# A change to a kernel

A Trainium2 kernel in raw Bass. Each change is traced through the code before it is run; then its result is given, and at the end why.

## The inputs

From the reference program:

~~~python
kernel_name = 'mk_recurrent_d1_jaxref_r4_a24a5a'
_drawn_inputs = setup_inputs
def setup_inputs(seed: int=0):
    np.random.seed(seed)
    _w = jnp.asarray
    def _L0_attn_setup():
        import jax, jax.numpy as jnp
        import numpy as np
        B, S, D, H = (4, 1024, 256, 16)
        DH = D // H
        key = jax.random.key(seed)
        ks = jax.random.split(key, 6)
        std = 0.02
        return {'hidden_states': jax.random.normal(ks[0], (B, S, D), jnp.float32), 'Wq': jax.random.normal(ks[1], (D, D), jnp.float32) * std, 'bq': jnp.zeros((D,), jnp.float32), 'Wqa': jax.random.normal(ks[2], (D, H), jnp.float32) * std, 'bqa': jnp.zeros((H,), jnp.float32), 'Wk': jax.random.normal(ks[3], (D, D), jnp.float32) * std, 'bk': jnp.zeros((D,), jnp.float32), 'Wka': jax.random.normal(ks[4], (D, H), jnp.float32) * std, 'bka': jnp.zeros((H,), jnp.float32), 'Wt': jax.random.normal(ks[5], (D, D), jnp.float32) * std, 'bt': jnp.zeros((D,), jnp.float32)}
    _L0_attn_in = _L0_attn_setup()
    def _L0_ffn_setup():
        import jax, jax.numpy as jnp
        import numpy as np
        B, S, H, F, E, K = (2, 256, 256, 512, 8, 2)
        key = jax.random.key(seed)
        ks = jax.random.split(key, 5)
        scale_h = 1.0 / np.sqrt(H)
        scale_f = 1.0 / np.sqrt(F)
        return {'inputs': jax.random.normal(ks[0], (B, S, H), dtype=jnp.float32), 'router_w': jax.random.normal(ks[1], (H, E), dtype=jnp.float32) * scale_h, 'w1': jax.random.normal(ks[2], (E, H, F), dtype=jnp.float32) * scale_h, 'w3': jax.random.normal(ks[3], (E, H, F), dtype=jnp.float32) * scale_h, 'w2': jax.random.normal(ks[4], (E, F, H), dtype=jnp.float32) * scale_f}
    _L0_ffn_in = _L0_ffn_setup()
    _d = {'L0_attn_hidden_states': _L0_attn_in['hidden_states'], 'L0_attn_Wq': _L0_attn_in['Wq'], 'L0_attn_bq': _L0_attn_in['bq'], 'L0_attn_Wqa': _L0_attn_in['Wqa'], 'L0_attn_bqa': _L0_attn_in['bqa'], 'L0_attn_Wk': _L0_attn_in['Wk'], 'L0_attn_bk': _L0_attn_in['bk'], 'L0_attn_Wka': _L0_attn_in['Wka'], 'L0_attn_bka': _L0_attn_in['bka'], 'L0_attn_Wt': _L0_attn_in['Wt'], 'L0_attn_bt': _L0_attn_in['bt'], 'L0_ffn_router_w': _L0_ffn_in['router_w'], 'L0_ffn_w1': _L0_ffn_in['w1'], 'L0_ffn_w3': _L0_ffn_in['w3'], 'L0_ffn_w2': _L0_ffn_in['w2']}
    _x0 = _d['L0_attn_hidden_states']
    _d['L0_attn_hidden_states'] = jax.random.normal(jax.random.fold_in(jax.random.key(seed), 1), (8, 1024, 256), dtype=_x0.dtype)
    del _x0
    return _d
def setup_inputs(seed=0):
    import zlib
    import numpy as np
    out = dict(_drawn_inputs(seed))
    spreads = {'L0_attn_bq': (0.0, 0.362),
     'L0_attn_bqa': (0.0, 0.8),
     'L0_attn_bk': (0.0, 0.8),
     'L0_attn_bka': (0.0, 0.8),
     'L0_attn_bt': (0.0, 0.357)}
    factors = {'L0_attn_Wqa': 64.0, 'L0_attn_Wk': 24.831, 'L0_attn_Wka': 8.0, 'L0_attn_Wt': 8.0}
    for name, (base, spread) in spreads.items():
        noise = np.random.default_rng([zlib.crc32(name.encode()), seed]).standard_normal(out[name].shape)
        drawn = base * np.exp(spread * noise) if base else spread * noise
        out[name] = jnp.asarray(drawn.astype(out[name].dtype))
    for name, factor in factors.items():
        out[name] = (out[name] * factor).astype(out[name].dtype)
    return out
~~~

## The kernel

This version passes the check below. Parts that the changes do not touch are left out, as marked.

~~~python
import concourse.bass as bass
from concourse import mybir
from contextlib import ExitStack
def recurrent_attention_moe(
    nc: bass.Bass,
    x_in: bass.AP,
    Wq_in: bass.AP,
    bq_in: bass.AP,
    Wqa_in: bass.AP,
    bqa_in: bass.AP,
    Wk_in: bass.AP,
    bk_in: bass.AP,
# ... lines 13 to 21 left out
):
# ... lines 23 to 25 left out
    i32 = mybir.dt.int32
# ... lines 27 to 29 left out
    X = mybir.AxisListType.X
    ds = bass.ds
    P = 128
    B, S, D = x_in.shape
    H = bqa_in.shape[0]
    DH = D // H
    E, _, F = w1_in.shape
    T = B * S
    NT = T // P
    KC = D // P
    FC = F // P
    BT = 4
    NB = NT // BT
    GB = 4
    NG = B // GB
    BPG = NB // NG
    TPB = S // P
    HP = P // GB
    TS = 256
# ... lines 49 to 55 stand in the diff
    XSC_LOG = 10
    CH = KC * F
    assert CH == FC * D and NS % 2 == 1 and E == BPG
    NCH = 3 * E
    LOADS = 2 + 1 + 2 * KC + 2 + 2 * GB
    FAR = -3.0e38
# ... lines 62 to 68 stand in the diff
        at += sum(shares)
    assert at == NCH
# ... lines 71 to 78 left out
    with ctx:
        def sb(name, shape, dt):
            return ctx.enter_context(nc.sbuf_tensor(name, shape, dt))
        def sem(name):
            return ctx.enter_context(nc.semaphore(name))
        WR = sb("weights", [P, (NCH + 1) * 2 * CH], fp16)
        XX = sb("xn_both_ways", [P, 2 * BPG * BT * D], fp32)
        RA = sb("work", [P, RAW], fp32)
        AT = sb("attention_work", [P, 6 * D], fp32)
        Wq = sb("Wq", [P, KC, D], fp32)
        Wk = sb("Wk", [P, KC, D], fp32)
# ... lines 90 to 92 left out
        identh = sb("identh", [P, P], fp16)
        before = sb("before", [P, P], bf16)
        zerosh = sb("zerosh", [P, D], fp16)
        onesb = sb("onesb", [P, P], bf16)
        headmask = sb("headmask", [P, KC, HP], fp32)
        Wqa = sb("Wqa", [P, KC, HP], fp32)
        Wka = sb("Wka", [P, KC, HP], fp32)
        rw = sb("rw", [P, KC, E], fp32)
        bcol = sb("bcol", [P, 2, KC], fp32)
        sbias = sb("sbias", [P, 2], fp32)
# ... lines 103 to 109 left out
        imp = sb("imp", [P, 2, NT], fp32)
        woff = sb("woff", [P, NS], i32)
        rowoff = sb("rowoff", [P, NS], i32)
# ... lines 113 to 119 stand in the diff
                n *= s
            size = {fp16: 2, bf16: 2}.get(dt, 4)
            v = region[:, at:at + n * size // 4]
            if dt != fp32:
                v = v.bitcast(dt)
            if len(shape) == 1:
                return v
            names = "abcd"[:len(shape)]
            kw = {c: s for c, s in zip(names[1:], shape[1:])}
            return v.rearrange("p (" + " ".join(names) + ") -> p " + " ".join(names), **kw)
        def weight_view(chunk):
            return WR[:, (chunk + 1) * 2 * CH:(chunk + 2) * 2 * CH].bitcast(fp32)
        XN = view(XX, 0, [BPG * BT, D])
        XNf = view(XX, 0, [BPG * BT * D])
        XT = view(XX, BPG * BT * D, [BPG * BT * KC * P])
# ... lines 135 to 140 left out
        A = view(AT, S + D, [KC, P])
        pxT = view(AT, S + D, [KC, P])
        SQ = [view(AT, q * CH // 2, [CH], bf16) for q in range(2)]
        assert S == CH == 4 * D
# ... lines 145 to 158 stand in the diff
        meanvar = [view(RA, o + 2 * BW + 32 * q + 24, [BT, 2]) for q in range(2)]
        assert o + 2 * BW + 64 <= RAW
# ... lines 161 to 169 left out
        ot = oy + 2 * SUB * D
        YG = [[view(XX, (2 * q + c) * D, [D]) for c in range(2)] for q in range(TQ)]
        assert 2 * TQ * D <= 4 * D + 4 * TS
        XR = [view(XX, ot + q * D, [D]) for q in range(TQ)]
# ... lines 174 to 183 stand in the diff
        WTP = [view(XX, of + (B + 2 + 2 * q) * D, [KC, D]) for q in range(2)]
        brow = view(XX, of + (B + 6) * D, [2, D])
        bqrep = view(XX, of + (B + 8) * D, [KC, P])
# ... lines 187 to 206 stand in the diff
        s_cm = sem("constants_made")
        s_pc = sem("pool_chain")
        s_dc = sem("vector_chain")
# ... lines 210 to 212 left out
        s_x = [sem(f"x_loaded{q}") for q in range(2)]
# ... lines 214 to 219 left out
        s_xsfree = sem("xn_halves_free")
        s_tr = sem("xn_transposed")
        s_xtb = sem("xnT_block_ready")
        s_rt = sem("router_done")
# ... lines 224 to 241 left out
        s_nm = sem("weight_norms_done")
        s_nx = sem("weight_norm_max_ready")
# ... lines 244 to 246 left out
        s_choice = sem("choices_ready")
        s_rank = sem("ranks_done")
        s_slots = sem("slots_ready")
# ... lines 250 to 263 left out
        s_yb = sem("expert_out_copied")
        s_yst = sem("expert_out_stored")
        s_yfree = sem("expert_out_free")
# ... lines 267 to 272 left out
        s_fa = sem("first_expert_weighted")
        s_tg = [sem(f"tail_gathered{q}") for q in range(TQ)]
        s_tx = [sem(f"tail_x_loaded{q}") for q in range(TQ)]
# ... lines 276 to 278 left out
        s_f = sem("ffn_out_ready")
        s_sf = sem("gate_ready")
        s_o = sem("out_ready")
        s_ost = [sem(f"out_stored{q}") for q in range(TQ)]
        s_ofree = sem("out_free")
        block = ctx.enter_context(nc.Block())
        class Chain:
# ... lines 286 to 293 left out
            def leave(self, turns):
                assert self.n - self.at == self.steps, (self.n - self.at, self.steps)
# ... lines 296 to 315 stand in the diff
                sp.dma_start(rows(XN, m), rows(x_t, m + grp * BPG)).then_inc(s_x[q], 16)
            def store_block(i, grp, q, more):
                m = i * 2 + q
                sp.wait_ge(s_lo, m + (grp * BPG + 1))
# ... lines 320 to 332 stand in the diff
                if not first:
                    sp.wait_ge(s_sct[q], i * (2 * BT * 16))
# ... lines 335 to 340 stand in the diff
            with sp.Fori(0, BPG // 2 - 2) as i:
                for q in range(2):
                    load_halves(i + 1, q)
            sp.wait_ge(s_px, 2)
            load_block(0, 1, 0)
# ... lines 346 to 354 stand in the diff
                if e == E:
                    sp.wait_ge(s_zero, 16 * E)
# ... lines 357 to 365 stand in the diff
                sp.dma_start(brow[:, m, :], src.rearrange("(a n) -> a n", a=1).broadcast_to([P, D])
                             ).then_inc(s_tl, 16)
            sp.wait_ge(s_px, 2 * NG)
            sp.wait_ge(s_zero, 16 * (E + 1))
            for q in range(2):
                sp.wait_ge(s_sct[q], NB // 2 * (2 * BT * 16))
            def row_of(t):
                src = rowoff[0:1, t:t + 1] if isinstance(t, int) else rowoff[0:1, ds(t, 1)]
# ... lines 374 to 380 left out
            def store_tile(t, q):
                sp.wait_ge(s_yb, t + (1 + CREDIT))
                sp.dma_start(rows(y_t, t, SUB), YB[q]).then_inc(s_yst, 16)
                sp.wait_ge(s_yst, t * 16 + 16)
                sp.sem_inc(s_yfree, 1)
# ... lines 386 to 394 left out
            def load_tail(j, q):
                at = slice(j, j + 1) if isinstance(j, int) else ds(j, 1)
                sp.dma_start(XR[q], x_t[:, at, :]).then_inc(s_tx[q], 16)
# ... lines 398 to 404 stand in the diff
                load_tail(q, q)
            with sp.Fori(0, NT // TQ - 1) as i:
                for q in range(TQ):
# ... lines 408 to 410 left out
                    sp.sem_inc(s_ofree, 1)
            for q in range(TQ):
                store_tail(NT // TQ - 1, q)
            for q in range(TQ):
                sp.wait_ge(s_ost[q], NT // TQ * 16)
        @block.gpsimd
        def _(pool):
# ... lines 418 to 421 left out
            g.memset(sbias[:, :], 0.0).then_inc(s_cm, 1)
# ... lines 423 to 428 left out
            ch(g.affine_select(out=identf[:, :], in_=identf[:, :], compare_op=ALU.not_equal, fill=1.0,
                               base=0, pattern=[[-1, P]], channel_multiplier=1))
            g.tensor_copy(iotaE[:, :], itemp[:, 0:E])
# ... lines 432 to 438 stand in the diff
                               base=0, pattern=[[P, KC], [-DH, HP]], channel_multiplier=1))
            g.affine_select(out=headmask[:, :, :], in_=headmask[:, :, :], compare_op=ALU.is_ge, fill=0.0,
# ... lines 441 to 449 stand in the diff
                pool.wait_ge(s_scl[q], i * 16 + 16)
                pool.sem_inc(s_turn, 1)
                cols = gcol[:, q * BT:(q + 1) * BT, :]
                g.tensor_copy(cols, rowidx[:, ds(k * BT, BT), :]).then_inc(s_col, 1)
                pool.wait_ge(s_col, k + 1)
                pool.sem_inc(s_turn, 1)
                for u in range(BT):
                    for c in range(2):
                        pool.indirect_dma_start(
# ... lines 459 to 470 stand in the diff
                    j = i * TQ + q
                    pool.wait_ge(s_f, j + 1)
                    pool.sem_inc(s_turn, 1)
                    g.tensor_copy(gcol[:, q, :], rowidx[:, ds(j, 1), :]).then_inc(s_tc, 1)
# ... lines 475 to 482 left out
        def _(act):
            a = nc.scalar
            ch = Chain(act, s_ac)
            def load_expert(e, q):
                for m, src in enumerate((w1_in, w3_in, w2_in)):
                    of = src[e:e + 1] if isinstance(e, int) else src[ds(e, 1)]
                    of = of.rearrange("a (c p) n -> p (a c) n", p=P)
                    slot = e * 3 + (m + 1)
                    dst = (WR[:, slot * 2 * CH:(slot + 1) * 2 * CH] if isinstance(e, int) else
                           WR[:, ds(slot * (2 * CH), 2 * CH)]).bitcast(fp32)
                    act.dma_start(dst.rearrange("p (c n) -> p c n", c=of.shape[1]), of).then_inc(s_w[q], 16)
            load_expert(0, 0)
            load_expert(1, 1)
            for m, dst in enumerate((WqT, WkT)):
                act.wait_ge(s_wT, m + 1)
                a.copy(dst[:, :, :].rearrange("p c n -> p (c n)"), psTf[m][:, 0:KC * D]).then_inc(s_wTc, 1)
            def hi(c):
# ... lines 500 to 502 left out
                a.activation(WR[:, c * 2 * CH:c * 2 * CH + CH], weight_view(c), ACT.Copy,
                             scale=sc[:, k:k + 1]).then_inc(s_whi, 1)
            def attention(n, split, after_probs=lambda: None):
                act.wait_ge(s_A, n + 1)
                a.copy(A.rearrange("p c n -> p (c n)"), psX[:, 0:KC * P]).then_inc(s_Ac, 1)
                for c in split[0]:
                    hi(c)
                act.wait_ge(s_mx, n + 1)
                a.activation(PR, psS.rearrange("p b n -> p (b n)"), ACT.Exp,
                             bias=small[:, 4:5], scale=SCALE, accum_out=small[:, 5:6]).then_inc(s_ex, 1)
                after_probs()
                act.wait_ge(s_pt, n + 1)
                a.copy(PT, psT[0]).then_inc(s_ptc, 1)
                for c in split[1]:
                    hi(c)
                act.wait_ge(s_pxt, n + 1)
                a.copy(pxT.rearrange("p c n -> p (c n)"), psX[:, 256:256 + KC * P]).then_inc(s_pxtc, 1)
# ... lines 520 to 529 left out
            def block_steps(i, grp, q, prefetch=False, first=False, more=True):
                m = i * 2 + q
                n = m + grp * BPG
                def square(w):
# ... lines 534 to 537 left out
                    act.wait_ge(s_nm, m * 3 + (w + 1))
                    slot = m * 3 + (w + 1)
# ... lines 540 to 543 left out
                act.wait_ge(s_xsfree, n + 1)
                src = XN[:, m * BT:(m + 1) * BT, :] if isinstance(m, int) else XN[:, ds(m * BT, BT), :]
                a.activation(XS[q][:, :, 0, :], src, ACT.Copy, scale=XSC).then_inc(s_hi, 1)
# ... lines 547 to 555 left out
            def blocks(grp):
                for q in range(2):
                    block_steps(0, grp, q, prefetch=not grp, first=not q)
                with act.Fori(0, BPG // 2 - 2) as i:
                    for q in range(2):
                        block_steps(i + 1, grp, q, prefetch=not grp)
# ... lines 562 to 583 stand in the diff
                a.copy(XG[q].rearrange("p c k t -> p (c k t)"), psXG[:, q, :, :].rearrange("p c t -> p (c t)")
                       ).then_inc(s_xg, 1)
            def silu_hi(t, q):
                for h in range(2):
# ... lines 588 to 590 left out
                    a.activation(SG[:, 2 * h:2 * h + 2, :], PS[:, 2 * h:2 * h + 2, 0:TS], ACT.Silu,
                                 scale=sc[:, 2:3]).then_inc(s_sg, 1)
# ... lines 593 to 595 left out
            def copy_out(t, q):
                act.wait_ge(s_y, t + 1)
                act.wait_ge(s_yfree, t + 1)
                a.activation(YB[q].rearrange("p s d -> p (s d)"), psY[:, q, :, :].rearrange("p s d -> p (s d)"),
                             ACT.Copy, scale=sc[:, 7:8]).then_inc(s_yb, 1)
# ... lines 601 to 613 left out
            silu_hi(t + 1, 0)
            copy_out(t, 1)
# ... lines 616 to 643 stand in the diff
                k = 1 if c % 3 == 2 else 0
# ... lines 645 to 648 left out
            def attention(n, during_scores, during_sums):
# ... lines 650 to 652 left out
                else:
                    v.tensor_tensor(WA, wka4, pooled[:, 0, :, grp * GB:(grp + 1) * GB].rearrange("p c (b a) -> p c b a", a=1)
                                    .broadcast_to([P, KC, GB, HP]), ALU.mult).then_inc(s_wa, 1)
# ... lines 656 to 662 left out
                v.tensor_scalar(small[:, 4:5], small[:, 6:7], SCALE, None, ALU.mult).then_inc(s_mx, 1)
# ... lines 664 to 667 left out
                v.tensor_scalar(pxn, psX[:, 0:D], small[:, 5:6], None, ALU.mult).then_inc(s_pxn, 1)
                dve.wait_ge(s_pv, n + 1)
                pv = psTf[1][:, 0:KC * P].rearrange("p (c b h) -> p c b h", c=KC, b=GB)
                own = A.rearrange("p c (b h) -> p c b h", b=GB)
# ... lines 672 to 675 left out
                dst = pooled[:, k, :, grp * GB:(grp + 1) * GB]
# ... lines 677 to 688 left out
            def statistics(m, grp, q, nth):
# ... lines 690 to 698 left out
                v.tensor_scalar(small[:, 16 + 8 * q:16 + 8 * q + BT], meanvar[q][:, :, 1], EPS, None,
                                ALU.add).then_inc(s_var, 1)
            def norm(m, q, w):
                dve.wait_ge(s_nm, m * 3 + (w + 1 + CREDIT))
                dst = wmax[:, w, m:m + 1] if isinstance(m, int) else wmax[:, w, ds(m, 1)]
                v.reduce_max(dst, psNorm[(3 * q + w) % 2][:, 0:F if w < 2 else D], X).then_inc(s_nx, 1)
            def block_steps(i, grp, q, more=True, first=False):
# ... lines 706 to 725 left out
                src = XN[:, m * BT:(m + 1) * BT, :] if isinstance(m, int) else XN[:, ds(m * BT, BT), :]
                v.scalar_tensor_tensor(XS[q][:, :, 1, :], src, XSC, XS[q][:, :, 0, :],
# ... lines 728 to 734 stand in the diff
                with dve.Fori(0, BPG // 2 - 2) as i:
                    ch.enter(i, 2 * 6)
                    for q in range(2):
# ... lines 738 to 743 stand in the diff
                    norm(BPG - 1, 1, 2)
            blocks(0)
            dve.wait_ge(s_nx, 3 * E + CREDIT)
# ... lines 747 to 762 left out
            v.tensor_tensor(sc[:, 7:8], sc[:, 3:4], sc[:, 5:6], ALU.mult).then_inc(s_scale, 1)
            dve.wait_ge(s_scale, 1)
# ... lines 765 to 820 stand in the diff
                ones = small[:, 40:48]
                ch(v.scalar_tensor_tensor(n_t, iotaE[:, :], -float(RG), taken, ALU.mult, ALU.add))
                ch(v.tensor_scalar(small_i[:, 0:E], n_t, float(TS - 1), None, ALU.add))
                ch(v.tensor_scalar(small_i[:, 0:E], small_i[:, 0:E], TS.bit_length() - 1, None,
                                   ALU.logical_shift_right))
                ch(v.tensor_copy(n_t, small_i[:, 0:E]))
                ch(v.memset(ones, 1.0))
                ch(v.tensor_tensor_scan(ends, ones, n_t, 0.0, ALU.mult, ALU.add))
                ch(v.tensor_tensor(shift, ends, n_t, ALU.subtract))
                ch(v.tensor_scalar(shift, shift, float(TS), None, ALU.mult))
                ch(v.scalar_tensor_tensor(shift, iotaE[:, :], -float(RG), shift, ALU.mult, ALU.add))
                v.tensor_tensor(steps, shift[:, 1:E], shift[:, 0:E - 1], ALU.subtract)
                v.tensor_copy(zoff[:, 0:E], taken)
                v.tensor_scalar(zoff[:, E:E + 1], n_t[:, E - 1:E], float(TS), float((E - 1) * RG), ALU.mult, ALU.add)
                ch(v.tensor_scalar(tb[2], iotaT[:, :], ends[:, E - 1:E], float(TS), ALU.min, ALU.mult))
                ch(v.tensor_scalar(n_t, n_t, -float(TS), float(RG), ALU.mult, ALU.add))
                ch(v.tensor_scalar(tb[0], iotaT[:, :], ends[:, 0:1], None, ALU.is_ge))
                ch(v.scalar_tensor_tensor(tb[2], tb[0], n_t[:, 0:1], tb[2], ALU.mult, ALU.add))
                for e in range(1, E - 1):
                    ch(v.tensor_scalar(tb[1], iotaT[:, :], ends[:, e:e + 1], None, ALU.is_ge))
                    v.tensor_tensor(tb[0], tb[0], tb[1], ALU.add)
# ... lines 842 to 852 stand in the diff
            ch(v.tensor_tensor(brow[:, 0, :], brow[:, 0, :], brow[:, 1, :], ALU.add))
            for b in range(B + 1):
# ... lines 855 to 859 left out
                if b:
                    dve.wait_ge(s_eff, b)
                    v.tensor_tensor(WE[:, b - 1], psEff[(b - 1) % 2], Wq[:, :, :], ALU.add)
                    v.tensor_tensor(BE[:, b - 1, :], psBe[(b - 1) % 2], brow[:, 0, :], ALU.add).then_inc(s_we, 1)
# ... lines 864 to 872 left out
            for q in range(2):
                dve.wait_ge(s_sct[q], NB // 2 * (2 * BT * 16))
            v.tensor_copy(both, past.bitcast(u32)).then_inc(s_slots, 1)
            def hidden(t, q):
# ... lines 877 to 881 left out
                for h in range(2):
                    dve.wait_ge(s_hh, t * 2 + (h + 1))
                    v.tensor_tensor(HH[q][:, 1, 2 * h:2 * h + 2, :], SG[:, 2 * h:2 * h + 2, :],
                                    HH[q][:, 0, 2 * h:2 * h + 2, :], ALU.subtract).then_inc(s_hl, 1)
# ... lines 886 to 889 left out
            def batch(b):
                def ffn(u):
# ... lines 892 to 907 stand in the diff
                for u in range(1, TPB):
# ... lines 909 to 916 left out
        def _(pe):
            t_ = nc.tensor
            pe.wait_ge(s_cl, 16 * LOADS)
            pe.wait_ge(s_cm, 2)
# ... lines 921 to 926 left out
            def attention(n, after_scores=lambda: None):
# ... lines 928 to 978 left out
            def norms(m, q, ws):
                for w in ws:
# ... lines 981 to 983 left out
                    pe.wait_ge(s_nx, m * 3 + (w + 1))
# ... lines 985 to 987 left out
                    last.then_inc(s_nm, 1)
            def router(n, q):
                pe.wait_ge(s_xtb, n + 1)
                for u in range(BT):
                    j = n * BT + u
                    dst = psL[:, j, :] if isinstance(j, int) else psL[:, ds(j, 1), :]
# ... lines 994 to 999 stand in the diff
                    if not grp:
                        norms(n, q, (0,))
                    transpose(n, q)
                    if not grp:
                        norms(n, q, (1,))
                    if not first:
                        router(n - 1, 1 - q)
                    if not grp:
# ... lines 1008 to 1028 stand in the diff
            pe.wait_ge(s_bq, 1)
            for b in range(B):
# ... lines 1031 to 1045 left out
            def offset(t):
                src = woff[0:1, t:t + 1] if isinstance(t, int) else woff[0:1, ds(t, 1)]
# ... lines 1048 to 1071 left out
            def down(t, q):
                w = offset(t)
                pe.wait_ge(s_hl, t * 2 + 2)
                pe.wait_ge(s_yb, t + 1)
# ... lines 1076 to 1100 left out
            def batch(b):
                def turn(u):
                    q = u % TQ
# ... lines 1104 to 1114 stand in the diff
                        last = t_.matmul(psAtt[q], XC[q][:, kc, :], WE[:, ds(b, 1), kc, :],
                                         start=kc == 0, stop=kc == KC - 1)
# ... lines 1117 to 1143 left out
~~~

## The check

Each version is built for the chip and then run in the instruction-level simulator with its race detector on. The run must end, and the outputs must be finite and agree with the reference within bounds. A version can fail by a data race, a semaphore race, a deadlock, NaN or inf, wrong values, a read of memory that it has not written, or a refusal by the build. The simulator fills memory that was never written with NaN and refuses most reads of bytes that still belong to an earlier tile.

## Change 1, to the kernel above

~~~diff
--- before.py
+++ after.py
@@ -49,7 +49,9 @@
     SUB = TS // P
     NS = 2 * T // TS + E - 1
     RG = T + TS
-    NTG = NT // NG
+    NR = 2 * NG
+    BPR = NB // NR
+    NTR = NT // NR
     EPS = 1e-5
     SCALE = float(DH) ** -0.5
     XSC = 1024.0
@@ -62,7 +64,7 @@
     RAW = 6208
     CREDIT = 2
     TQ = 4
-    SHARES = ((2, 2), (3, 3), (1, 1), (6, 6))
+    SHARES = ((3, 3), (3, 3), (3, 3), (3, 3))
     SPLITS, at = [], 0
     for shares in SHARES:
         SPLITS.append([range(at, at + shares[0]), range(at + shares[0], at + sum(shares))])
@@ -113,7 +115,7 @@
         zoff = sb("zoff", [P, E + 1], i32)
         iotaT = sb("iotaT", [P, NS], fp32)
         iotaE = sb("iotaE", [P, E], fp32)
-        notfirst = sb("notfirst", [P, NTG], fp32)
+        notfirst = sb("notfirst", [P, NTR], fp32)
         def view(region, at, shape, dt=fp32):
             n = 1
             for s in shape:
@@ -145,14 +147,16 @@
         BW = BT * D
         XS = [view(RA, q * BW, [BT, 2, D], fp16) for q in range(2)]
         XTB = [view(RA, 2 * BW + q * BW, [BT, KC, P]) for q in range(2)]
-        EJ = E * NTG
-        r_ = [view(RA, n * EJ, [E, NTG]) for n in range(7)]
-        rf = [view(RA, n * EJ, [EJ]) for n in range(7)]
-        rc = [view(RA, 7 * EJ + n * NTG, [NTG]) for n in range(8)]
-        rci = [view(RA, 7 * EJ + 8 * NTG + n * NTG, [NTG], i32) for n in range(2)]
-        Mh = view(RA, 9 * EJ, [EJ], bf16)
-        tb = [view(RA, 10 * EJ + n * NS, [NS]) for n in range(4)]
-        assert 10 * NTG <= 2 * EJ and 10 * EJ + 4 * NS <= 4 * BW and 2 * EJ <= 512
+        EJ = E * NTR
+        IN_BLOCKS = NR - 2
+        at_routing = [AT if part == IN_BLOCKS else RA for part in range(NR)]
+        route = [([view(reg, n * EJ, [E, NTR]) for n in range(7)],
+                  [view(reg, n * EJ, [EJ]) for n in range(7)],
+                  [view(reg, 7 * EJ + n * NTR, [NTR]) for n in range(4)],
+                  [view(reg, 7 * EJ + (4 + n) * NTR, [NTR], i32) for n in range(2)],
+                  view(reg, 8 * EJ, [EJ], bf16)) for reg in at_routing]
+        tb = [view(RA, 9 * EJ + n * NS, [NS]) for n in range(3)]
+        assert 6 * NTR <= EJ and 9 * EJ + 3 * NS <= 4 * BW and 9 * EJ <= 6 * D and 2 * EJ <= 512
         o = 4 * BW
         SC = [view(RA, o + q * BW, [BT, 2 * D], fp16) for q in range(2)]
         stats = [view(RA, o + 2 * BW + 32 * q, [BT, 6]) for q in range(2)]
@@ -174,10 +178,8 @@
         XH = [view(XX, ot + (4 + q) * D, [2, KC, P], fp16) for q in range(TQ)]
         XHf = [view(XX, ot + (4 + q) * D, [2 * D], fp16) for q in range(TQ)]
         OB = [view(XX, ot + (8 + q) * D, [D]) for q in range(TQ)]
-        XC = [view(XX, ot + (12 + q) * D, [KC, P]) for q in range(2)]
-        FF = [view(XX, ot + (14 + q) * D, [D]) for q in range(2)]
-        SF = [view(XX, ot + (16 + q) * D, [D]) for q in range(2)]
-        of = ot + 18 * D
+        SF = [view(XX, ot + (12 + q) * D, [D]) for q in range(TQ)]
+        of = ot + 16 * D
         assert of >= BPG * BT * D
         BE = view(XX, of, [B, D])
         Wt = view(XX, of + B * D, [KC, D])
@@ -187,20 +189,24 @@
         assert of + (B + 9) * D <= 2 * BPG * BT * D
         WE = view(RA, 0, [B, KC, D])
         assert B * KC * D <= 4 * BW
+        XC = [view(RA, 4 * BW + q * D, [KC, P]) for q in range(TQ)]
+        FF = [view(RA, 4 * BW + (TQ + q) * D, [D]) for q in range(TQ)]
+        assert 2 * TQ * D <= 2 * BW
         PS = ctx.enter_context(nc.psum_tensor("PS", [P, 8, 512], fp32))
         psT = [PS[:, 2 * q:2 * q + 2, :].rearrange("p b (u t) -> p (b u) t", t=P) for q in range(2)]
         psTf = [PS[:, 2 * q:2 * q + 2, :].rearrange("p b n -> p (b n)") for q in range(2)]
         psS = PS[:, 4:6, :]
         psX = PS[:, 6, :]
         psL = PS[:, 7, :].rearrange("p (n e) -> p n e", e=E)
-        psRank = PS[:, 2, 0:EJ]
-        psCnt = PS[:, 2, EJ:2 * EJ]
+        bank = [6 if part == IN_BLOCKS else 2 for part in range(NR)]
+        psRank = [PS[:, n, 0:EJ] for n in bank]
+        psCnt = [PS[:, n, EJ:2 * EJ] for n in bank]
         psGU = [PS[:, f, :].rearrange("p (m t) -> p m t", m=2) for f in range(FC)]
         psXG = PS[:, 4:6, :].bitcast(fp16).rearrange("p b (c t) -> p b c t", t=TS)
         psY = PS[:, 6:8, :].rearrange("p b (s d) -> p b s d", d=D)
         psNorm = [PS[:, 4 + q, :] for q in range(2)]
-        psC = [PS[:, 4 + q, 0:D].rearrange("p (c t) -> p c t", c=KC) for q in range(2)]
-        psAtt = [PS[:, q, 0:D] for q in range(2)]
+        psC = [PS[:, 4 + q, 0:D].rearrange("p (c t) -> p c t", c=KC) for q in range(TQ)]
+        psAtt = [PS[:, q, 0:D] for q in range(TQ)]
         psEff = [PS[:, q, :].rearrange("p (c n) -> p c n", c=KC) for q in range(2)]
         psBe = [PS[:, 2 + q, 0:D] for q in range(2)]
         s_cl = sem("constants_loaded")
@@ -296,20 +302,21 @@
                 self.n, self.off = self.at + self.steps * turns, None
         @block.sync
         def _(sp):
-            for dst, src in ((Wq, Wq_in), (Wk, Wk_in)):
-                sp.dma_start(dst[:, :, :], src.rearrange("(c p) n -> p c n", p=P)).then_inc(s_cl, 16)
-            sp.dma_start(rw[:, :, :], router_in.rearrange("(c p) n -> p c n", p=P)).then_inc(s_cl, 16)
-            for m, src in enumerate((bq_in, bk_in)):
-                for c in range(KC):
-                    sp.dma_start(bcol[:, m, c:c + 1], src[c * P:(c + 1) * P].rearrange("(p a) -> p a", a=1)
-                                 ).then_inc(s_cl, 16)
-            sp.wait_ge(s_cm, 1)
-            for dst, src in ((Wqa, Wqa_in), (Wka, Wka_in)):
-                sp.dma_start(dst[:, :, 0:H], src.rearrange("(c p) n -> p c n", p=P)).then_inc(s_cl, 16)
-            for m, src in enumerate((bqa_in, bka_in)):
-                for b in range(GB):
-                    sp.dma_start(sbias[HP * b:HP * b + H, m:m + 1],
-                                 src.rearrange("(n a) -> n a", a=1)).then_inc(s_cl, 16)
+            def load_constants():
+                for dst, src in ((Wq, Wq_in), (Wk, Wk_in)):
+                    sp.dma_start(dst[:, :, :], src.rearrange("(c p) n -> p c n", p=P)).then_inc(s_cl, 16)
+                sp.dma_start(rw[:, :, :], router_in.rearrange("(c p) n -> p c n", p=P)).then_inc(s_cl, 16)
+                for m, src in enumerate((bq_in, bk_in)):
+                    for c in range(KC):
+                        sp.dma_start(bcol[:, m, c:c + 1], src[c * P:(c + 1) * P].rearrange("(p a) -> p a", a=1)
+                                     ).then_inc(s_cl, 16)
+                sp.wait_ge(s_cm, 1)
+                for dst, src in ((Wqa, Wqa_in), (Wka, Wka_in)):
+                    sp.dma_start(dst[:, :, 0:H], src.rearrange("(c p) n -> p c n", p=P)).then_inc(s_cl, 16)
+                for m, src in enumerate((bqa_in, bka_in)):
+                    for b in range(GB):
+                        sp.dma_start(sbias[HP * b:HP * b + H, m:m + 1],
+                                     src.rearrange("(n a) -> n a", a=1)).then_inc(s_cl, 16)
             def rows(ap, n, tiles=BT):
                 return ap[:, n * tiles:(n + 1) * tiles, :] if isinstance(n, int) else ap[:, ds(n * tiles, tiles), :]
             def load_block(m, grp, q):
@@ -320,13 +327,18 @@
                 sp.dma_start(rows(xs_t, m + grp * BPG), XS[q].rearrange("p u c d -> p u (c d)")
                              ).then_inc(s_xsst[q], 16)
                 if more:
-                    load_block(m + 2, grp, q)
+                    load_block(m + 3, grp, 1 - q)
                 sp.wait_ge(s_xsst[q], i * 16 + (grp * (BPG // 2) * 16 + 16))
                 sp.sem_inc(s_xsfree, 1)
-            def store_blocks(grp):
-                with sp.Fori(0, BPG // 2 - 1) as i:
+            def store_blocks(grp, before_last=lambda: None):
+                sp.wait_ge(s_x[0], grp * (BPG // 2) * 16 + 16)
+                load_block(2, grp, 0)
+                with sp.Fori(0, BPG // 2 - 2) as i:
                     for q in range(2):
                         store_block(i, grp, q, True)
+                store_block(BPG // 2 - 2, grp, 0, True)
+                store_block(BPG // 2 - 2, grp, 1, False)
+                before_last()
                 for q in range(2):
                     store_block(BPG // 2 - 1, grp, q, False)
             def load_halves(i, q, first=False):
@@ -335,6 +347,7 @@
                 sp.dma_start(SC[q], rows(xs_t, i * 2 + q)).then_inc(s_scl[q], 16)
             load_block(0, 0, 0)
             load_block(1, 0, 1)
+            load_constants()
             store_blocks(0)
             for q in range(2):
                 load_halves(0, q, True)
@@ -346,9 +359,13 @@
             load_block(1, 1, 1)
             for q in range(2):
                 load_halves(BPG // 2 - 1, q)
-            store_blocks(1)
-            for q in range(2):
-                load_halves(BPG // 2, q)
+            def load_first_part():
+                for q in range(2):
+                    load_halves(BPG // 2, q)
+            store_blocks(1, load_first_part)
+            with sp.Fori(0, BPR // 2) as i:
+                for q in range(2):
+                    load_halves(i + (BPG // 2 + 1), q)
             sp.wait_ge(s_tables, 1)
             zeros = zerosh[:, :].rearrange("p (s d) -> p s d", s=1).broadcast_to([P, SUB * 2, D])
             for e in range(E + 1):
@@ -357,9 +374,9 @@
                 row = sp.value_load(zoff[0:1, e:e + 1], min_val=0, max_val=E * RG - TS)
                 sp.dma_start(sorted_dram[ds(row, TS), :].rearrange("(p s) (c d) -> p (s c) d", p=P, d=D), zeros
                              ).then_inc(s_zero, 16)
-            with sp.Fori(0, BPG // 2 - 1) as i:
+            for i in range(BPG // 2 + 1 + BPR // 2, NB // 2):
                 for q in range(2):
-                    load_halves(i + (BPG // 2 + 1), q)
+                    load_halves(i, q)
             sp.wait_ge(s_sc, 2 * NG)
             sp.dma_start(Wt, Wt_in.rearrange("(c p) n -> p c n", p=P)).then_inc(s_tl, 16)
             for m, src in enumerate((bq_in, bt_in)):
@@ -398,7 +415,7 @@
                 sp.dma_start(XHf[q], xs_t[:, at, :]).then_inc(s_tx[q], 16)
             def store_tail(i, q):
                 j = i * TQ + q
-                sp.wait_ge(s_o, j + (1 + CREDIT))
+                sp.wait_ge(s_o, j + (1 + TQ))
                 at = slice(j, j + 1) if isinstance(j, int) else ds(j, 1)
                 sp.dma_start(out_t[:, at, :], OB[q]).then_inc(s_ost[q], 16)
             for q in range(TQ):
@@ -432,7 +449,7 @@
             g.tensor_copy(iotaT[:, :], itemp)
             ch(g.tensor_copy(identh[:, :], identf[:, :]))
             g.affine_select(out=notfirst[:, :], in_=notfirst[:, :], compare_op=ALU.not_equal, fill=0.0, base=0,
-                            pattern=[[1, NTG]], channel_multiplier=0)
+                            pattern=[[1, NTR]], channel_multiplier=0)
             ch(g.affine_select(out=before[:, :], in_=onesb[:, :], compare_op=ALU.is_gt, fill=0.0,
                                base=0, pattern=[[1, P]], channel_multiplier=-1))
             ch(g.affine_select(out=headmask[:, :, :], in_=headmask[:, :, :], compare_op=ALU.is_ge, fill=0.0,
@@ -441,9 +458,9 @@
                             base=DH - 1, pattern=[[-P, KC], [DH, HP]], channel_multiplier=-1
                             ).then_inc(s_cm, 1)
             pool.sem_inc(s_xsfree, CREDIT)
-            for s in (s_nm, s_nx, s_yb, s_yfree, s_o):
+            for s in (s_nm, s_nx, s_yb, s_yfree):
                 pool.sem_inc(s, CREDIT)
-            for s in (s_f, s_ofree):
+            for s in (s_f, s_ofree, s_o):
                 pool.sem_inc(s, TQ)
             def scatter(i, q):
                 k = i * 2 + q
@@ -459,12 +476,12 @@
                             out=sorted_dram, in_=SC[q][:, u, :], in_offset=None,
                             out_offset=bass.IndirectOffsetOnAxis(ap=gcol[:, q * BT + u, c:c + 1], axis=0)
                         ).then_inc(s_sct[q], 16)
-            for grp in range(NG):
-                pool.wait_ge(s_slots, grp + 1)
-                with pool.Fori(0, BPG // 2) as i:
+            for part in range(NR):
+                pool.wait_ge(s_slots, part + 1)
+                with pool.Fori(0, BPR // 2) as i:
                     for q in range(2):
-                        scatter(i + grp * (BPG // 2), q)
-            pool.wait_ge(s_slots, NG + 1)
+                        scatter(i + part * (BPR // 2), q)
+            pool.wait_ge(s_slots, NR + 1)
             pool.wait_ge(s_yst, NS * 16)
             with pool.Fori(0, NT // TQ) as i:
                 for q in range(TQ):
@@ -562,22 +579,22 @@
                 for q in range(2):
                     block_steps(BPG // 2 - 1, grp, q, more=not q)
                 keep(BPG - 1, grp, 1)
-            def choice_weights(grp):
-                act.wait_ge(s_choice, 2 * grp + 1)
-                a.activation(rc[4], rc[3], ACT.Exp).then_inc(s_choice, 1)
+            def choice_weights():
+                act.wait_ge(s_choice, NR)
+                a.activation(imp[:, 1, :], imp[:, 1, :], ACT.Exp).then_inc(s_choice, 1)
             act.preload_act_table(ACT.Sqrt)
             root(0, 0)
             blocks(0)
             act.preload_act_table(ACT.Exp)
             act.wait_ge(s_scale, 1)
-            attention(0, SPLITS[0], lambda: choice_weights(0))
+            attention(0, SPLITS[0])
             attention(1, SPLITS[1])
             act.preload_act_table(ACT.Sqrt)
             root(BPG, 0)
             blocks(1)
             act.preload_act_table(ACT.Exp)
-            attention(2, SPLITS[2], lambda: choice_weights(1))
-            attention(3, SPLITS[3])
+            attention(2, SPLITS[2])
+            attention(3, SPLITS[3], choice_weights)
             act.preload_act_table(ACT.Silu)
             def copy_gather(t, q):
                 act.wait_ge(s_xgt, t + 1)
@@ -616,28 +633,32 @@
             copy_out(t + 1, 0)
             def turn(j, q):
                 act.wait_ge(s_ct, j + 1)
-                a.activation(XC[q % 2].rearrange("p c t -> p (c t)"), psC[q % 2].rearrange("p c t -> p (c t)"),
+                a.activation(XC[q].rearrange("p c t -> p (c t)"), psC[q].rearrange("p c t -> p (c t)"),
                              ACT.Copy, scale=1.0 / XSC).then_inc(s_xc, 1)
-            def first_expert(j, i, q, free=True):
+            def first_expert(j, i, q):
                 act.wait_ge(s_tg[q], i * 32 + 32)
-                if free:
-                    act.wait_ge(s_sf, j - 1)
-                a.activation(FF[q % 2], YG[q][0], ACT.Copy, scale=imp[:, 0, ds(j, 1)]).then_inc(s_fa, 1)
+                w = imp[:, 0, j:j + 1] if isinstance(j, int) else imp[:, 0, ds(j, 1)]
+                a.activation(FF[q], YG[q][0], ACT.Copy, scale=w).then_inc(s_fa, 1)
             def gate(j, q):
                 act.wait_ge(s_f, j + (1 + TQ))
-                a.activation(SF[q % 2], FF[q % 2], ACT.Silu).then_inc(s_sf, 1)
-            with act.Fori(0, NT // TQ) as i:
+                a.activation(SF[q], FF[q], ACT.Silu).then_inc(s_sf, 1)
+            def step(i, q, more=True):
+                j = i * TQ + q
+                if more:
+                    turn(j + 1, (q + 1) % TQ)
+                    first_expert(j + 1, i + (q + 1) // TQ, (q + 1) % TQ)
+                gate(j, q)
+            turn(0, 0)
+            first_expert(0, 0, 0)
+            with act.Fori(0, NT // TQ - 1) as i:
                 for q in range(TQ):
-                    j = i * TQ + q
-                    turn(j, q)
-                    first_expert(j, i, q, free=False)
-                    gate(j, q)
+                    step(i, q)
+            for q in range(TQ):
+                step(NT // TQ - 1, q, more=q < TQ - 1)
         @block.vector
         def _(dve):
             v = nc.vector
             ch = Chain(dve, s_dc)
-            dve.wait_ge(s_cl, 16 * LOADS)
-            dve.wait_ge(s_cm, 2)
             wqa4 = Wqa[:, :, :].rearrange("p c (a h) -> p c a h", a=1).broadcast_to([P, KC, GB, HP])
             wka4 = Wka[:, :, :].rearrange("p c (a h) -> p c a h", a=1).broadcast_to([P, KC, GB, HP])
             def lo(c):
@@ -728,7 +749,7 @@
                                        ALU.mult, ALU.subtract).then_inc(s_lo, 1)
                 if not grp:
                     norm(m, q, 0)
-            def blocks(grp):
+            def blocks(grp, *between):
                 statistics(0, grp, 0, 0)
                 for q in range(2):
                     block_steps(0, grp, q, first=not q)
@@ -738,6 +759,8 @@
                         block_steps(i + 1, grp, q)
                 ch.leave(BPG // 2 - 2)
                 for q in range(2):
+                    if between:
+                        between[q]()
                     block_steps(BPG // 2 - 1, grp, q, more=not q)
                 if not grp:
                     norm(BPG - 1, 1, 1)
@@ -765,56 +788,59 @@
             def split(chunks):
                 for c in chunks:
                     lo(c)
-            L, eq, cand, oh1, oh2, cum, cnt = r_
-            slot = cand
             taken = small[:, 48:56]
             n_t = small[:, 56:64]
+            experts = iotaE[:, :].rearrange("p (e a) -> p e a", a=1).broadcast_to([P, E, NTR])
+            resets = notfirst[:, :].rearrange("p (a j) -> p a j", a=1).broadcast_to([P, E, NTR])
             def over_e(ap):
                 return ap.rearrange("p e j -> p j e")
-            experts = iotaE[:, :].rearrange("p (e a) -> p e a", a=1).broadcast_to([P, E, NTG])
-            resets = notfirst[:, :].rearrange("p (a j) -> p a j", a=1).broadcast_to([P, E, NTG])
             def each_e(ap):
-                return ap.rearrange("p (a j) -> p a j", a=1).broadcast_to([P, E, NTG])
-            def choose(top, oh):
-                ch(v.reduce_max(top, over_e(L), X))
-                ch(v.tensor_tensor(eq, L, each_e(top), ALU.is_equal))
-                ch(v.scalar_tensor_tensor(cand, eq, -float(E), experts, ALU.mult, ALU.add))
-                ch(v.tensor_reduce(rc[2], over_e(cand), X, ALU.min))
-                ch(v.tensor_scalar(rc[2], rc[2], float(E), None, ALU.add))
-                ch(v.tensor_tensor(oh, experts, each_e(rc[2]), ALU.is_equal))
-            def choices(grp):
-                dve.wait_ge(s_rt, BPG * (grp + 1))
-                dve.wait_ge(s_xsfree, BPG * (grp + 1) + CREDIT)
-                ch(v.tensor_copy(L, psL[:, grp * NTG:(grp + 1) * NTG, :].rearrange("p j e -> p e j")))
+                return ap.rearrange("p (a j) -> p a j", a=1).broadcast_to([P, E, NTR])
+            def choices(part):
+                (L, eq, cand, oh1, oh2, cum, cnt), rf, rc, rci, chosen = route[part]
+                own = slice(part * NTR, (part + 1) * NTR)
+                def choose(top, oh):
+                    ch(v.reduce_max(top, over_e(L), X))
+                    ch(v.tensor_tensor(eq, L, each_e(top), ALU.is_equal))
+                    ch(v.scalar_tensor_tensor(cand, eq, -float(E), experts, ALU.mult, ALU.add))
+                    ch(v.tensor_reduce(rc[2], over_e(cand), X, ALU.min))
+                    ch(v.tensor_scalar(rc[2], rc[2], float(E), None, ALU.add))
+                    ch(v.tensor_tensor(oh, experts, each_e(rc[2]), ALU.is_equal))
+                dve.wait_ge(s_rt, BPR * (part + 1))
+                if part != IN_BLOCKS:
+                    dve.wait_ge(s_xsfree, BPG * (part // 2 + 1) + CREDIT)
+                ch(v.tensor_copy(L, psL[:, own, :].rearrange("p j e -> p e j")))
                 choose(rc[0], oh1)
                 ch(v.scalar_tensor_tensor(L, oh1, FAR, L, ALU.mult, ALU.add))
                 choose(rc[1], oh2)
-                v.tensor_tensor(rc[3], rc[1], rc[0], ALU.subtract).then_inc(s_choice, 1)
-                v.tensor_tensor(Mh.rearrange("p (e j) -> p e j", e=E), oh1, oh2, ALU.add).then_inc(s_rank, 1)
-            def slots(grp):
-                own = slice(grp * NTG, (grp + 1) * NTG)
-                dve.wait_ge(s_rank, 2 * grp + 2)
+                v.tensor_tensor(imp[:, 1, own], rc[1], rc[0], ALU.subtract).then_inc(s_choice, 1)
+                v.tensor_tensor(chosen.rearrange("p (e j) -> p e j", e=E), oh1, oh2, ALU.add).then_inc(s_rank, 1)
+            def slots(part):
+                (L, eq, slot, oh1, oh2, cum, cnt), rf, rc, rci, chosen = route[part]
+                own = slice(part * NTR, (part + 1) * NTR)
+                dve.wait_ge(s_rank, 2 * part + 2)
                 v.tensor_copy(L, resets)
-                ch(v.tensor_copy(cnt, psCnt.rearrange("p (e j) -> p e j", e=E)))
+                ch(v.tensor_copy(cnt, psCnt[part].rearrange("p (e j) -> p e j", e=E)))
                 ch(v.tensor_tensor_scan(rf[5], rf[0], rf[6], 0.0, ALU.mult, ALU.add))
-                ch(v.tensor_copy(n_t, cum[:, :, NTG - 1]))
+                ch(v.tensor_copy(n_t, cum[:, :, NTR - 1]))
                 ch(v.tensor_tensor(cum, cum, cnt, ALU.subtract))
-                ch(v.tensor_tensor(slot, cum, psRank.rearrange("p (e j) -> p e j", e=E), ALU.add))
-                if not grp:
+                ch(v.tensor_tensor(slot, cum, psRank[part].rearrange("p (e j) -> p e j", e=E), ALU.add))
+                if not part:
                     ch(v.tensor_scalar(taken, iotaE[:, :], float(RG), None, ALU.mult))
-                ch(v.tensor_tensor(slot, slot, taken.rearrange("p (e a) -> p e a", a=1).broadcast_to([P, E, NTG]),
+                ch(v.tensor_tensor(slot, slot, taken.rearrange("p (e a) -> p e a", a=1).broadcast_to([P, E, NTR]),
                                    ALU.add))
                 for c, oh in enumerate((oh1, oh2)):
                     ch(v.tensor_tensor(eq, oh, slot, ALU.mult))
-                    ch(v.tensor_reduce(rc[6 + c], over_e(eq), X, ALU.add))
-                    ch(v.tensor_copy(rci[c], rc[6 + c]))
+                    ch(v.tensor_reduce(rc[c], over_e(eq), X, ALU.add))
+                    ch(v.tensor_copy(rci[c], rc[c]))
                     last = v.tensor_copy(rowidx[:, own, c], rci[c].bitcast(u32))
                 last.then_inc(s_slots, 1)
                 ch(v.tensor_tensor(taken, taken, n_t, ALU.add))
-                dve.wait_ge(s_choice, 2 * grp + 2)
-                ch(v.tensor_scalar(rc[5], rc[4], 1.0, None, ALU.add))
-                ch(v.reciprocal(imp[:, 0, own], rc[5]))
-                ch(v.tensor_tensor(imp[:, 1, own], imp[:, 0, own], rc[4], ALU.mult))
+            def choice_weights():
+                dve.wait_ge(s_choice, NR + 1)
+                ch(v.tensor_scalar(imp[:, 0, :], imp[:, 1, :], 1.0, None, ALU.add))
+                ch(v.reciprocal(imp[:, 0, :], imp[:, 0, :]))
+                ch(v.tensor_tensor(imp[:, 1, :], imp[:, 0, :], imp[:, 1, :], ALU.mult))
             def tables():
                 ends = small[:, 32:40]
                 shift, steps = small[:, 16:24], small[:, 24:24 + E - 1]
@@ -842,11 +868,14 @@
                     ch(v.scalar_tensor_tensor(tb[2], tb[1], n_t[:, e:e + 1], tb[2], ALU.mult, ALU.add))
                 v.tensor_scalar(woff[:, :], tb[0], float(3 * 2 * CH), None, ALU.mult)
                 v.tensor_copy(rowoff[:, :], tb[2]).then_inc(s_tables, 1)
+            dve.wait_ge(s_cl, 16 * LOADS)
+            dve.wait_ge(s_cm, 2)
             attention(0, lambda: (choices(0), split(SPLITS[0][0])), lambda: (slots(0), split(SPLITS[0][1])))
-            attention(1, lambda: split(SPLITS[1][0]), lambda: split(SPLITS[1][1]))
-            blocks(1)
-            attention(2, lambda: (choices(1), split(SPLITS[2][0])), lambda: (slots(1), tables(), split(SPLITS[2][1])))
-            attention(3, lambda: split(SPLITS[3][0]), lambda: split(SPLITS[3][1]))
+            attention(1, lambda: (choices(1), split(SPLITS[1][0])), lambda: (slots(1), split(SPLITS[1][1])))
+            blocks(1, lambda: choices(IN_BLOCKS), lambda: slots(IN_BLOCKS))
+            attention(2, lambda: (choices(NR - 1), split(SPLITS[2][0])),
+                      lambda: (slots(NR - 1), tables(), split(SPLITS[2][1])))
+            attention(3, lambda: split(SPLITS[3][0]), lambda: (choice_weights(), split(SPLITS[3][1])))
             dve.wait_ge(s_tl, 16 * 3)
             v.tensor_copy(bqrep, bcol[:, 0, :].rearrange("p (c a) -> p c a", a=1).broadcast_to([P, KC, P])
                           ).then_inc(s_bq, 1)
@@ -892,16 +921,16 @@
                     j = b * TPB + u
                     q = u % TQ
                     dve.wait_ge(s_fa, j + 1)
-                    v.scalar_tensor_tensor(FF[q % 2], YG[q][1], imp[:, 1, ds(j, 1)], FF[q % 2], ALU.mult, ALU.add
+                    v.scalar_tensor_tensor(FF[q], YG[q][1], imp[:, 1, ds(j, 1)], FF[q], ALU.mult, ALU.add
                                            ).then_inc(s_f, 1)
                 def result(u):
                     j = b * TPB + u
                     q = u % TQ
                     dve.wait_ge(s_s, j + 1)
                     dve.wait_ge(s_ofree, j + 1)
-                    ch(v.tensor_tensor(OB[q], psAtt[q % 2], BE[:, ds(b, 1), :].rearrange("p a n -> p (a n)"), ALU.add))
+                    ch(v.tensor_tensor(OB[q], psAtt[q], BE[:, ds(b, 1), :].rearrange("p a n -> p (a n)"), ALU.add))
                     dve.wait_ge(s_sf, j + 1)
-                    ch(v.tensor_tensor(OB[q], OB[q], SF[q % 2], ALU.mult))
+                    ch(v.tensor_tensor(OB[q], OB[q], SF[q], ALU.mult))
                     dve.wait_ge(s_tx[q], b * (32 * TPB // TQ) + (32 * (u // TQ) + 32))
                     v.tensor_tensor(OB[q], OB[q], XR[q], ALU.add).then_inc(s_o, 1)
                 ffn(0)
@@ -994,6 +1023,11 @@
                     for kc in range(KC):
                         last = t_.matmul(dst, XTB[q][:, u, kc, :], rw[:, kc, :], start=kc == 0, stop=kc == KC - 1)
                 last.then_inc(s_rt, 1)
+            def ranks(part):
+                chosen = route[part][4]
+                pe.wait_ge(s_rank, 2 * part + 1)
+                t_.matmul(psRank[part], before[:, :], chosen, start=True, stop=True)
+                t_.matmul(psCnt[part], onesb[:, :], chosen, start=True, stop=True).then_inc(s_rank, 1)
             def blocks(grp):
                 def step(i, q, first=False):
                     n = i * 2 + (q + grp * BPG)
@@ -1008,21 +1042,21 @@
                         norms(n, q, (2,))
                 step(0, 0, True)
                 step(0, 1)
-                with pe.Fori(0, BPG // 2 - 1) as i:
+                with pe.Fori(0, BPG // 2 - 2) as i:
                     for q in range(2):
                         step(i + 1, q)
+                step(BPG // 2 - 1, 0)
+                if grp == NG - 1:
+                    ranks(IN_BLOCKS)
+                step(BPG // 2 - 1, 1)
                 router((grp + 1) * BPG - 1, 1)
-            def ranks(grp):
-                pe.wait_ge(s_rank, 2 * grp + 1)
-                t_.matmul(psRank, before[:, :], Mh, start=True, stop=True)
-                t_.matmul(psCnt, onesb[:, :], Mh, start=True, stop=True).then_inc(s_rank, 1)
             blocks(0)
             attention(0, lambda: ranks(0))
             pe.wait_ge(s_pooled, 1)
-            attention(1)
+            attention(1, lambda: ranks(1))
             pe.wait_ge(s_pooled, 2)
             blocks(1)
-            attention(2, lambda: ranks(1))
+            attention(2, lambda: ranks(NR - 1))
             pe.wait_ge(s_pooled, 3)
             attention(3)
             pe.wait_ge(s_pooled, 4)
@@ -1104,11 +1138,11 @@
                     pe.wait_ge(s_tx[q], b * (32 * TPB // TQ) + (32 * (u // TQ) + 32))
                     for kc in range(KC):
                         for hl in range(2):
-                            last = t_.matmul(psC[q % 2][:, kc, :], XH[q][:, hl, kc, :], identh[:, :],
+                            last = t_.matmul(psC[q][:, kc, :], XH[q][:, hl, kc, :], identh[:, :],
                                              start=hl == 0, stop=hl == 1)
                     last.then_inc(s_ct, 1)
                 def product(u):
-                    q = u % 2
+                    q = u % TQ
                     pe.wait_ge(s_xc, b * TPB + (u + 1))
                     pe.wait_ge(s_o, b * TPB + (u + 1))
                     for kc in range(KC):
~~~

### Trace

1. Hunks in order.
- Constants: NR=4, BPR=4, NTR=16; SHARES becomes four (3,3).
- `notfirst` has 16 columns.
- Routing scratch is per part, in RA, or in AT for part 2; EJ=128.
- XC, FF, SF get four buffers; XC/FF move to RA.
- `psRank`/`psCnt` use bank 6 for part 2, else bank 2. `psC` uses banks 4-7, `psAtt` banks 0-3.
- SP: constants load after x blocks 0 and 1; x prefetch distance is 3; half loads are regrouped.
- Pool: `s_o` credit is 4; scatters run in four parts.
- ACT: one Exp over `imp[:, 1, :]`; the tail is software pipelined.
- DVE: the `s_cl`/`s_cm` waits move later; choices and slots have four parts, part 2 inside `blocks(1)`.
- PE: `ranks` per part, `psC[q]`, `psAtt[q]`.

2. Sizes. SHARES sums to 24 = NCH. Scratch: 7*128=896, four rc reach 960, two rci reach 992 (≤1024), and `chosen` spans 1024..1088. `tb` spans 1152..1365, below 4096. AT holds 1536 and 9*EJ=1152 fits. 2*EJ=256 columns fit a bank. XC/FF occupy RA 4096..6144, below RAW 6208, above WE (0..4096). `of` drops by 2*D; `ot` rests partly on left-out lines, so `assert of >= BPG * BT * D` cannot be fully checked.

3. x loads. Can two DMAs be in flight on one `s_x[q]`? Block 2 goes on `s_x[0]` only after `sp.wait_ge(s_x[0], grp * (BPG // 2) * 16 + 16)`. At m=0, `load_block(m + 3, grp, 1 - q)` puts block 3 on `s_x[1]`, which block 1 used. SP has waited for `s_lo` ≥ 1. DVE's `more` must act in the part of `block_steps` before the `s_lo` increment, since only `norm` follows it. That is where `statistics` of the next block, and its wait for block 1, would stand; those lines are left out. Middle trip m=3 loads block 6 on `s_x[0]`, after block 4. m=4 loads block 7; m=5,6,7 load none. Each semaphore gets four loads.

4. Half loads. Indices 0; 1,2; 3; 4 (`load_first_part`); 5,6 from `i + (BPG // 2 + 1)`; then `range(7, 8)`. Eight each, none twice. Load i needs scatter i-1. Load 3 needs scatter 2, in part 1, enabled by `slots(1)` in attention 1. Load 4 needs scatter 3, also part 1, and reads blocks 8 and 9, already stored. Load 5 needs scatter 4, from `slots(2)`; load 6 needs scatter 5. Load 7 needs scatter 6, from `slots(3)`, which precedes `tables()`. None of these needs a later SP instruction.

5. Constants. PE waits for all of `s_cl`; SP issues those loads before `store_blocks(0)` and needs only `s_cm` ≥ 1. DVE now runs `blocks(0)` and the scale arithmetic before its wait. The printed parts use XN, XS, psNorm and wmax; lines 747-762 are left out.

6. `s_rank` and `s_slots`. Part p: DVE raises `s_rank` to 2p+1, PE waits for it and raises it to 2p+2, and DVE waits for 2p+2. Part 2 on DVE: choices(2), block 14, slots(2), block 15. On PE: step for 14, ranks(2), step for 15. PE needs only value 5, raised before block 14, so there is no cycle. `s_slots` reaches 4, then 5 with the copy to `both`; Pool waits for NR+1=5.

7. Part 2's memory. Is AT or bank 6 busy? Squares use AT only with the weight norms of `blocks(0)`. A and pxT start at 1280, above 1088. ACT writes PR in attention 2 only after `s_mx`, which DVE raises after slots(2). PE next writes `psX` after block 15's transposes, which need DVE's normalised block 15, behind slots(2) on DVE. Bank 2 for `ranks(1)` follows DVE's last read of attention 0's sums, because choices(1) comes later on DVE; the next sums need `s_pxn`, raised after `slots(1)`.

8. Bank 7. choices(2) reads `psL[:, own, :]`, rows 32..47, after `s_rt` ≥ 12. Which routers may still run? Router 13 follows transpose 14 on PE, and block 14 is normalised by DVE only after choices(2). Router 12 follows transpose 13, so it may still be writing rows 48..51 of bank 7; the printed waits show nothing for the 13th `s_rt`. The bytes are disjoint. By the Trainium skill's PSUM page, two engines on one bank and quadrant at once collide even at disjoint columns. Only timing could keep router 12's eight small matmuls apart from DVE's read, and that is not an order. choices(0) with `s_rt` ≥ 4 has a like question against router 7, though the scale computation and attention's start come first, partly on left-out lines. This one stays open.

9. Choice weights. Four DVE increments make `s_choice` 4; ACT's Exp makes 5; DVE waits for 5. ACT runs it in `after_probs` of attention 3, after `s_mx`, while DVE waits in `during_sums`, after `s_mx` was raised. No cycle. All 64 columns of `imp[:, 1, :]` are written by four slices of 16. `rc[c]` is reused in slots only after the difference was read earlier on the same queue, with chained instructions between.

10. Scratch in RA. Parts 0, 1 and 3 overwrite XS after `s_xsfree` ≥ 10, 10, 18, so the stores have landed. ACT rewrites XS in `blocks(1)` from XN that DVE normalises after slots(1).

11. Tail. At step j, ACT does turn(j+1), first_expert(j+1), gate(j). At j=7, turn(8) needs PE past product(7), which needs `s_xc` ≥ 8 (done in step 6) and `s_o` ≥ 8, which is results 0..3 plus the credit of 4; gates 0..6 are done. first_expert(8) needs gather 8, which needs ffn(4). gate(7) needs ffn(7), before result(6) on DVE. The last step skips the lookahead. `psAtt[q]` is reused after result j-4; SF[q] is rewritten after ffn(j), which follows result(j-2). Banks 6 and 7 first take turns 2 and 3; if PE keeps one turn ahead (lines left out), product(0) has waited for `s_xc` ≥ 1, which ACT raises after its last `copy_out`. `store_tail` waits for j+5, matching the new credit.

12. Weighing. Counts, buffers and cycles close. The riskiest access is DVE's read of `psL` for part 2 beside router 12 in the same bank: the bytes are disjoint and covered by `dve.wait_ge(s_rt, BPR * (part + 1))`, but the bank is not provably idle. A second risk is constants used in unseen lines before the moved wait. A pass is the likelier forecast, with a bank race as the main alternative.

Verdict before the run: it passes the check (chance of passing: 62 in 100).

### Result

The version failed with a data race.

~~~text
PsumBankConflict: PSUM bank conflict (core 0): PE WRITE(PS) and the earlier DVE READ(PS) both use PSUM bank 7, partitions 0-31, and nothing orders them: the earlier instruction is DVE instruction #406 and engine PE is only synchronized with DVE instructions through #405.
Prior Instruction I-2829 : DVE TensorCopy wait:S[router_done]>=12 out=[dt.float32@attention_work_set:[[1536, 128], [1, 128]]] in=[dt.float32@PS_set+3840:[[4096, 128], [1, 8], [8, 16]]]  update:S[vector_chain]++1
Current Instruction I-4155 :  PE Matmult out=[dt.float32@PS_set:R[PE_tmp_4153][[4096, 128], [1, 8]]] in=[dt.float32@rw_set:[[16, 128], [1, 8]], dt.float32@work_set+2048:[[6208, 128], [1, 128]]] start_tensor_calc=True stop_tensor_calc=False tile_size=(128, 128) tile_position=(0, 0) 
~~~

## Trying a fix

Step 8 found this fault: DVE #406 is part 2's `psL` copy behind `router_done` ≥ 12, and the PE `Matmult` is router 12's, in bank 7. DVE must count router 12 too. Part 0's question against router 7, raised there, gets its wait as well.

~~~diff
--- before.py
+++ after.py
@@ -807,6 +807,8 @@
                     ch(v.tensor_scalar(rc[2], rc[2], float(E), None, ALU.add))
                     ch(v.tensor_tensor(oh, experts, each_e(rc[2]), ALU.is_equal))
-                dve.wait_ge(s_rt, BPR * (part + 1))
-                if part != IN_BLOCKS:
+                if part == IN_BLOCKS:
+                    dve.wait_ge(s_rt, BPR * (part + 1) + 1)
+                else:
+                    dve.wait_ge(s_rt, BPG * (part // 2 + 1))
                     dve.wait_ge(s_xsfree, BPG * (part // 2 + 1) + CREDIT)
                 ch(v.tensor_copy(L, psL[:, own, :].rearrange("p j e -> p e j")))
~~~

With 13 counted, router 12 is finished before the read, and router 13 stays behind transpose 14, which needs DVE's later block 14. Router 12 likely needs nothing from DVE beyond block 13, but the copy to `XTB` is left out, so a deadlock is possible. Waits of 8, 8 and 16 close bank 7 for the other parts. The untested tail, with banks 6 and 7 in `psC`, is the larger risk; a pass is more likely than not. Chance of passing: 70 in 100.

The patched version passed the check.

The run confirms that the race and any deadlock of the new wait are gone in the simulator; it was not run on a chip. The patch cures the fault and gives up the overlap of part 2's read with router 12. "Waits of 8, 8 and 16" are not all new: only part 0's count changed, from 4 to 8, a change no run tested alone. That router 12 needs nothing later from DVE was a guess at left-out lines, and that transpose 14 waits for DVE's later block 14 rests on left-out lines too.

## Why change 1 failed

The deciding rule comes from the Trainium skill's PSUM page: two engines on one bank and quadrant at the same time collide even at disjoint columns. Before the change, `dve.wait_ge(s_rt, BPG * (grp + 1))` had counted all routers of the group before the read. If the two overlapped on a chip, it would raise `PSUM_COLLISION` and could return wrong logits.

The trace in hindsight. Step 8 named the exact pair, cited the collision rule, and said that only timing kept the two apart. It then ended "This one stays open". Step 12 was right that the bytes read are disjoint and covered by `dve.wait_ge(s_rt, BPR * (part + 1))`, and it granted that the bank was not provably idle. Its forecast of a pass was wrong, because the rule goes by the bank and quadrant and not by the bytes.

That wait reaches 12, the count of routers 0 to 11, and cannot cover the 13th. A pair that nothing orders is a fault for the race detector even where the timing keeps the two apart, so step 8 already decided the forecast.

Step 8's second question, part 0 at `s_rt` ≥ 4 against router 7, was not shown to fail by any run. The patched version waits for 8 there.

To carry over. When a read of PSUM results is moved to a point where another engine may still be producing later ones, check which producer can already be running past the awaited count and whether it writes the same bank and quadrant. Disjoint columns do not order or separate two engines.
